# A change to a kernel

A Trainium2 kernel in raw Bass. Each change is traced through the code before it is run; then its result is given, and at the end why.

## The inputs

From the reference program:

~~~python
kernel_name = 'mk_seq_postln_d1_jaxref_r8_bd0da1'
_drawn_inputs = setup_inputs
def setup_inputs(seed: int=0):
    np.random.seed(seed)
    _w = jnp.asarray
    def _L0_attn_setup():
        import jax, jax.numpy as jnp
        import numpy as np
        B, T, D, H = (4, 256, 128, 16)
        HD = D // H
        EPS = 1e-05
        NEG = 10000000000.0
        key = jax.random.key(seed)
        k1, k2, k3 = jax.random.split(key, 3)
        return {'target': jax.random.normal(k1, (B, T, D), dtype=jnp.float32), 'w_qkv': jax.random.normal(k2, (D, 3 * D), dtype=jnp.float32) * 0.02, 'w_proj': jax.random.normal(k3, (D, D), dtype=jnp.float32) * (0.02 / np.sqrt(24.0)), 'b_proj': jnp.zeros((D,), dtype=jnp.float32), 'ln_gamma': jnp.ones((D,), dtype=jnp.float32), 'ln_beta': jnp.zeros((D,), dtype=jnp.float32)}
    _L0_attn_in = _L0_attn_setup()
    def _L0_ffn_setup():
        import jax, jax.numpy as jnp
        import numpy as np
        B, S, D, E, F = (2, 128, 128, 14, 256)
        key = jax.random.key(seed)
        k0, k1, k2, k3 = jax.random.split(key, 4)
        h = jax.random.normal(k0, (B, S, D), jnp.float32)
        gate_w = jax.random.normal(k1, (E, D), jnp.float32) * 0.02
        w1 = jax.random.normal(k2, (E, D, F), jnp.float32) * (1.0 / np.sqrt(D).astype(np.float32))
        b1 = jnp.zeros((E, F), jnp.float32)
        w2 = jax.random.normal(k3, (E, F, D), jnp.float32) * (1.0 / np.sqrt(F).astype(np.float32))
        b2 = jnp.zeros((E, D), jnp.float32)
        return {'h': h, 'gate_w': gate_w, 'w1': w1, 'b1': b1, 'w2': w2, 'b2': b2}
    _L0_ffn_in = _L0_ffn_setup()
    _d = {'L0_attn_target': _L0_attn_in['target'], 'L0_attn_w_qkv': _L0_attn_in['w_qkv'], 'L0_attn_w_proj': _L0_attn_in['w_proj'], 'L0_attn_b_proj': _L0_attn_in['b_proj'], 'L0_attn_ln_gamma': _L0_attn_in['ln_gamma'], 'L0_attn_ln_beta': _L0_attn_in['ln_beta'], 'L0_ffn_gate_w': _L0_ffn_in['gate_w'], 'L0_ffn_w1': _L0_ffn_in['w1'], 'L0_ffn_b1': _L0_ffn_in['b1'], 'L0_ffn_w2': _L0_ffn_in['w2'], 'L0_ffn_b2': _L0_ffn_in['b2']}
    _x0 = _d['L0_attn_target']
    _d['L0_attn_target'] = jax.random.normal(jax.random.fold_in(jax.random.key(seed), 1), (16, 256, 128), dtype=_x0.dtype)
    del _x0
    return _d
def setup_inputs(seed=0):
    import zlib
    import numpy as np
    out = dict(_drawn_inputs(seed))
    spreads = {'L0_attn_b_proj': (0.0, 0.1),
     'L0_attn_ln_gamma': (1.0, 0.2),
     'L0_attn_ln_beta': (0.0, 0.1),
     'L0_ffn_b1': (0.0, 0.349),
     'L0_ffn_b2': (0.0, 0.1)}
    factors = {'L0_attn_w_qkv': 8.0, 'L0_attn_w_proj': 8.0}
    for name, (base, spread) in spreads.items():
        noise = np.random.default_rng([zlib.crc32(name.encode()), seed]).standard_normal(out[name].shape)
        drawn = base * np.exp(spread * noise) if base else spread * noise
        out[name] = jnp.asarray(drawn.astype(out[name].dtype))
    for name, factor in factors.items():
        out[name] = (out[name] * factor).astype(out[name].dtype)
    return out
~~~

## The kernel

This version passes the check below. Parts that the changes do not touch are left out, as marked.

~~~python
from contextlib import ExitStack
import concourse.bass as bass
from concourse import mybir
F32 = mybir.dt.float32
BF16 = mybir.dt.bfloat16
U32 = mybir.dt.uint32
I32 = mybir.dt.int32
ALU = mybir.AluOpType
ACT = mybir.ActivationFunctionType
X = mybir.AxisListType.X
P = 128
H = 16
EPS = 1e-5
NEG = -1e30
def after(eng, sem, count):
    if not isinstance(count, int) or count > 0:
        eng.wait_ge(sem, count)
def transformer_layer(nc, x, w_qkv, w_proj, b_proj, ln_gamma, ln_beta, gate_w, w1, b1, w2, b2, out):
    B, T, D = x.shape
    E, _, F = w1.shape
    HD = D // H
    SCALE = float(HD) ** -0.5
    TT = T // P
# ... lines 24 to 56 left out
    with ExitStack() as ctx:
        def sb(name, shape, dt=F32):
            return ctx.enter_context(nc.sbuf_tensor(name, shape, dt))
        def ps(name, shape, dt=F32):
            return ctx.enter_context(nc.psum_tensor(name, shape, dt))
        def sem(name):
            return ctx.enter_context(nc.semaphore(name))
        ident = sb("ident", [P, P])
# ... lines 65 to 70 left out
        minus_half = sb("minus_half", [P, 4])
        warm = sb("warm", [P, 1])
# ... lines 73 to 134 left out
        x2_all = sb("x2_all", [P, B, TT * D])
# ... lines 136 to 146 left out
        tiles = sb("tiles", [P, E])
        ones_e = sb("ones_e", [P, E])
        tiles_end = sb("tiles_end", [P, E])
        ended = sb("ended", [P, E])
        skip = sb("skip", [P, E])
        skipped = sb("skipped", [P, E])
        n_ended = sb("n_ended", [P, 1])
        n_skipped = sb("n_skipped", [P, 1])
        tile_f = sb("tile_f", [P, 2])
        expert_part = sb("expert_part", [1, LISTED])
        block_part = sb("block_part", [1, LISTED])
        expert_sum = sb("expert_sum", [1, LISTED // XR])
        block_sum = sb("block_sum", [1, LISTED // 2])
# ... lines 160 to 165 stand in the diff
        esum = sb("esum", [P, NT])
        wgt = sb("wgt", [P, NT, 2])
        assert PIECE <= XR + YR
        tile_rows = sb("tile_rows", [P, XR + YR, ROW])
        rows = tile_rows[:, 0:XR]
        y_rows = tile_rows[:, XR:XR + YR]
        pad = tile_rows[:, 0:PIECE]
        rows_t = sb("rows_t", [P, HR, P])
        expert_now = probs[:, :, :].rearrange("p n q -> p (n q)")[:, 0:XR * SIZE].rearrange("p (s n) -> p s n", s=XR)
        hT = sb("hT", [P, HR, FC, P])
        got = [stack[:, :, :, :].rearrange("p r h q -> p (r h q)").bitcast(F32)[:, 0:NT * D].rearrange(
            "p (i d) -> p i d", d=D) for stack in (q_stack, k_stack)]
        late = probs[:, :, :].rearrange("p n q -> p (n q)")
        OUT = 4
        clipped = late[:, 0:2 * CH * D].rearrange("p (c i d) -> p c i d", c=2, d=D)
# ... lines 181 to 189 stand in the diff
        M_both = ps("M", [P, 1024])
        M = [M_both[:, 512 * i:512 * i + 512] for i in range(2)]
        O = ps("O", [P, 512])
        G = ps("G", [P, 512])
        M1_bf = M[1][:, :].bitcast(BF16)
        acc = [None, O, *(S[i // 2][:, (i % 2) * 512:(i % 2) * 512 + CH * D] for i in range(4)), M[0], G]
        first_acc = (G[:, 0:TT * D], M[1][:, 0:TT * D])
        def prepared(t):
            return (S[t][:, 0:T], S[t][:, 512:512 + 2 * T]) if t < 2 else (G[:, 0:T], G[:, 0:2 * T])
        def projected(t):
            return prepared(t)[1]
        hidden = [S[i // FC][:, (i % FC) * 512:(i % FC) * 512 + P] for i in range(2 * FC)]
        wqk_in = sem("wqk_in")
# ... lines 203 to 208 left out
        warmed = sem("warmed")
# ... lines 210 to 284 left out
        padded = sem("padded")
        rows_in = [sem(f"rows_in{i}") for i in range(XR)]
        sent = [sem(f"sent{i}") for i in range(YR)]
        rows_turned = sem("rows_turned")
        rows_copied = sem("rows_copied")
        expert_ready = sem("expert_ready")
        got_in = [sem(f"got_in{i}") for i in range(NCH)]
        minus_mean_done = sem("minus_mean_done")
        acc_done = sem("acc_done")
        diag_done = sem("diag_done")
        clipped_done = sem("clipped_done")
        x3_done = sem("x3_done")
        x3_last = sem("x3_last")
# ... lines 298 to 304 stand in the diff
        gelu_done = sem("gelu_done")
# ... lines 306 to 311 stand in the diff
        out_sent = [sem(f"out_sent{i}") for i in range(OUT)]
        first_in = sem("first_in")
        fin_last = sem("fin_last")
        def run(eng, body):
            for t in range(B + 6):
                body(t, t % R, t // R)
        def run_tiles(eng, body):
            for s in range(TILES + 5):
# ... lines 320 to 327 stand in the diff
                    if 0 <= c - lag < NCH:
                        stage(c - lag, (half - lag) % 2)
            for c in range(NCH + 4):
                body(c, c % 2)
        M_UNITS = [(1, 0, 2), (1, 2, 2), (0, 0, 4), (1, 4, 2), (1, 6, 2), (0, 4, 4)]
        NM = len(M_UNITS)
        assert NP == 8
        SELECTED = (3, 4, 5, 6)
        def s_unit(t, u):
            return (t - 3, u - 2) if u >= 2 else (t - 4, u + NP - 2)
        def pv_quad(t, u):
            return {2: (t - 4, 2), 3: (t - 4, 3), 5: (t - 3, 0), 7: (t - 3, 1)}.get(u)
        def stack_count(t):
            return 16 * 14 * (t // R + 1)
        def wait_apart(eng, sem, count, *more):
            if not isinstance(count, int):
                count = eng.to_reg(count)
            elif count <= 0:
                return
            eng.wait_ge(weights_in, 80)
            for s in (sem, *more):
                eng.wait_ge(s, count)
# ... lines 350 to 353 left out
        def experts_of(eng, turn):
            return eng.value_load(expert_word[0:1, bass.ds(turn, 1)], min_val=0, max_val=(1 << EXPERT_BITS * XR) - 1)
# ... lines 356 to 359 left out
        def _(sp):
# ... lines 361 to 379 left out
            def body(t, r, lap):
                if t + 1 >= R and on(t + 1):
                    after(sp, xT_ready, t + 2 - R)
                    sp.dma_start(xin[:, (r + 1) % R], x_tiles[t + 1]).then_inc(x_in[(r + 1) % R], 16)
                if on(t - 3):
                    after(sp, residuals, 2 * (t - 3 - R + 1))
                    sp.dma_start(xres[:, (r - 3) % R], x_tiles[t - 3]).then_inc(xres_in[(r - 3) % R], 16)
                if on(t):
                    after(sp, s_ready, NP * (t + 1 - R))
# ... lines 389 to 422 left out
                if t == B + 4:
                    sp.wait_ge(iotas, 6)
                    sp.dma_start(sorted_rows[bass.ds(E * REGION, P)], pad[:, 0]).then_inc(padded, 16)
            run(sp, body)
            sp.wait_ge(words_done, 2)
            def blocks_of(i):
                return sp.value_load(block_word[0:1, bass.ds(i, 1)], min_val=0, max_val=(1 << 2 * BLOCK_BITS) - 1)
            first_blocks = [blocks_of(i) for i in range(XR // 2)]
            blocks = [0]
            def load_rows(s, q, turn):
                if is_tile(s):
# ... lines 434 to 443 left out
                    sp.dma_start(rows[:, q], sorted_rows[bass.ds(n * P, P)]).then_inc(rows_in[q], 16)
            run_tiles(sp, load_rows)
            for q in range(YR):
                sp.wait_ge(sent[q], 16 * len(range(q, TILES, YR)))
            by_chunk = results.rearrange("(k p c i) d -> c k p i d", k=2, p=P, i=CH)
            for c in range(NCH):
                if c >= 2:
                    sp.wait_ge(got_in[c - 2], 32)
                if c == 0:
                    for k in range(2):
                        sp.dma_start(got[k][:, 0:TT], by_chunk[c, k, :, 0:TT]).then_inc(first_in, 16)
                    for k in range(2):
                        sp.dma_start(got[k][:, TT:CH], by_chunk[c, k, :, TT:CH]).then_inc(got_in[c], 16)
                else:
# ... lines 458 to 465 stand in the diff
            for i in range(OUT):
                sp.wait_ge(out_sent[i], 16 * len(range(i, NCH, OUT)))
        @block.gpsimd
        def _(pool):
            pool.memset(ident[:, :], 0.0).then_inc(consts, 1)
            pool.memset(minus_half[:, :], -0.5).then_inc(consts, 1)
            pool.wait_ge(consts, 2)
            pool.affine_select(out=ident[:, :], in_=ident[:, :], compare_op=ALU.not_equal, fill=1.0, base=0,
                               pattern=[[-1, P]], channel_multiplier=1).then_inc(consts, 1)
            pool.wait_ge(consts, 3)
            pool.tensor_copy(ident_bf[:, :], ident[:, :]).then_inc(consts, 1)
            pool.memset(zeroed(k_stack[:, 0]), 0).then_inc(keys_zeroed[0], 1)
# ... lines 478 to 508 left out
            def body(t, r, lap):
                for u in range(NP):
                    if u == 4 and on(t - 5):
                        pool.wait_ge(stats2_done, 2 * TT * (t - 4))
                        pool.tensor_scalar(var_eps2[:, :], moments2[:, :, 1], EPS, None, ALU.add).then_inc(var2_done, 1)
                        pool.tensor_scalar(neg_mean2[:, :], moments2[:, :, 0], -1.0, None, ALU.mult).then_inc(var2_done, 1)
                        pool.wait_ge(var2_done, 2 * (t - 4))
                        pool.tensor_tensor(rstd2[:, :], var_eps2[:, :], minus_half[:, 0:TT], ALU.pow).then_inc(rstd2_done, 1)
                        pool.wait_ge(rstd2_done, t - 4)
                        pool.tensor_tensor(centre2[:, :], neg_mean2[:, :], rstd2[:, :], ALU.mult).then_inc(centred2, 1)
# ... lines 519 to 526 left out
                    if u == 6 and on(t - 4):
                        after(pool, ys_done, t - 4)
                        pool.tensor_tensor(x_beta[:, :, :], xres[:, r], beta_all[:, None, :].broadcast_to([P, TT, D]),
                                           ALU.add).then_inc(residuals, 1)
                    if u == 0 and on(t - 5):
                        pool.wait_ge(stats_done, 2 * TT * (t - 4))
                        after(pool, ys_done, t - 5)
                        pool.tensor_scalar(var_eps[:, :], moments[:, :, 1], EPS, None, ALU.add).then_inc(var_done, 1)
                        pool.wait_ge(var_done, t - 4)
                        pool.tensor_tensor(rstd[:, :], var_eps[:, :], minus_half[:, 0:TT], ALU.pow).then_inc(rstd_done, 1)
                    for n in scatters(t, u) if on(t - 6) else ():
# ... lines 538 to 542 left out
                        pool.indirect_dma_start(sorted_rows, bass.IndirectOffsetOnAxis(
                            ap=row_no[:, q * 2 * TT + n:q * 2 * TT + n + 1], axis=0), x2[:, q, n % 2, n // 2], None).then_inc(scattered[q], 16)
                        if t == B + 5 and n == 0:
                            pool.wait_ge(pad_at_done, 1)
                            pool.wait_ge(iotas, 6)
                            pool.indirect_dma_start(sorted_rows, bass.IndirectOffsetOnAxis(ap=pad_at[0:E * PIECES, 0:1], axis=0),
                                                    pad[0:E * PIECES].rearrange("p j d -> p (j d)"), None).then_inc(pieces_sent, 16)
                    if u == (0 if early(t) else 3) and on(t):
# ... lines 551 to 553 left out
                        pool.tensor_tensor(part_l[:, r], rest[:, :, :], part_m[:, r], ALU.subtract).then_inc(l_split, 1)
# ... lines 555 to 560 left out
                    if u == 5 and on(t - 4):
                        if t == 4:
                            pool.wait_ge(weights_in, 80)
                        pool.wait_ge(xres_in[r], 16 * ((t - 4) // R + 1))
                        after(pool, y_ready, t - 4)
                        pool.tensor_tensor(x_bproj[:, :, :], xres[:, r], bproj_all[:, None, :].broadcast_to([P, TT, D]),
                                           ALU.add).then_inc(residuals, 1)
            run(pool, body)
            def send(s, q, turn):
                if is_tile(s - 5):
                    slot = (s - 5) % YR
                    pool.wait_ge(y_biased, s - 4)
                    pool.indirect_dma_start(results, bass.IndirectOffsetOnAxis(ap=y_rows[:, slot, D:ROW].bitcast(U32), axis=0),
# ... lines 574 to 601 stand in the diff
                    if on(s):
                        act.wait_ge(s_ready, NP * s + n + 1)
                        after(act, pv_done, 4 * s - 4 + n // 2 + 1)
                        act.activation(probs[:, n].rearrange("p (a q) -> p a q", a=2),
                                       S[n % 2][:, :].rearrange("p (a q) -> p a q", a=2)[:, :, 0:T + P], ACT.Exp,
                                       scale=SCALE).then_inc(exp_done, 1)
                    if u == 1 and on(t) and t > 2:
                        act.wait_ge(xT_ready, t + 1)
                        act.copy(xT[:, r], G[:, 0:T]).then_inc(xT_copied, 1)
                    if u == (0 if early(t) else 2) and on(t):
                        act.wait_ge(qk_ready, t + 1)
                        if t >= R:
                            act.wait_ge(stacked[r], stack_count(t - R))
# ... lines 615 to 630 left out
                    if u == 3 and on(t - 4):
                        act.wait_ge(pv_done, 4 * (t - 3))
                        after(act, o_turned, 2 * (t - 4))
# ... lines 634 to 638 left out
                    if u == 5 and on(t - 5):
                        act.wait_ge(centred2, t - 4)
                        after(act, scattered[(r - 5) % R], 16 * 2 * TT * ((t - 5) // R))
                        after(act, x2_kept, t - 5)
                        for i in range(TT):
                            last = act.activation(x2[:, (r - 5) % R, 0, i, 0:D], ys[:, i], ACT.Identity, bias=centre2[:, i:i + 1],
                                                  scale=rstd2[:, i:i + 1])
# ... lines 646 to 652 left out
                    if u == 7 and on(t - 2):
                        act.wait_ge(shift_turned, t - 1)
                        after(act, shifted, 32 * (t - 1 - R))
                        act.copy(shift_t[:, (r - 2) % R], M1_bf[0:2 * H * TT, 0:P]).then_inc(shift_copied, 1)
                        if t == 2:
                            act.wait_ge(shift_copied, t - 1)
                            act.dma_start(q_stack[SHIFT:P:TILE, 0], shift_t[0:2 * NP * TT, 0]).then_inc(shifted, 16)
                    if u == 7 and on(t - 5):
                        act.wait_ge(x2_done, t - 4)
                        act.copy(x2[:, (r - 5) % R, 1, :, 0:D], x2[:, (r - 5) % R, 0, :, 0:D]).then_inc(x2_twice, 1)
                        act.copy(x2_all[:, t - 5].rearrange("p (i d) -> p i d", i=TT), x2[:, (r - 5) % R, 0, :, 0:D]).then_inc(x2_kept, 1)
                    if u == 7 and on(t - 3):
                        act.wait_ge(pv_done, 4 * (t - 3) + 2)
# ... lines 666 to 672 stand in the diff
                if is_tile(s):
                    act.wait_ge(rows_turned, s + 1)
                    after(act, h_ready, FC * (s - HR + 1))
                    act.copy(rows_t[:, s % HR], (G, O)[s % 2][:, 0:P]).then_inc(rows_copied, 1)
                if is_tile(s - 2):
                    after(act, layer2_done, s - 2 - HR + 1)
                    for f in range(FC):
                        act.wait_ge(h_ready, FC * (s - 2) + f + 1)
                        act.activation(hT[:, (s - 2) % HR, f], hidden[s % 2 * FC + f], ACT.Gelu,
# ... lines 682 to 688 stand in the diff
                        act.wait_ge(stacked[i], stack_count(B - R + i))
                if 0 <= n < 2 * NT:
# ... lines 691 to 712 stand in the diff
            dve.memset(ones_bf[:, :], 1.0).then_inc(numbered, 1)
            dve.memset(ones_e[:, :], 1.0).then_inc(numbered, 1)
            dve.memset(seen[0], 0.0).then_inc(seen_done, 1)
            for e in range(E):
                dve.memset(expert_no[:, e:e + 1], float(e)).then_inc(numbered, 1)
            dve.wait_ge(xT_ready, 1)
            dve.tensor_copy(xT[:, 0], prepared(0)[0]).then_inc(xT_copied, 1)
            dve.wait_ge(wqk_in, 16)
            for a in range(2):
                last = dve.tensor_copy(wqk[:, :, D // 2 * a:D // 2 * a + D // 2].rearrange("p w (d g) -> p w d g", d=HD),
                                       wqk_raw[:, 0:2 * D].rearrange("p (w g a d) -> p w a d g", w=2, g=NP, a=2)[:, :, a])
            last.then_inc(consts_v, 1)
            def fold_ident():
# ... lines 726 to 729 left out
            def numbers():
                dve.wait_ge(numbered, 2 + E)
                for a in range(2):
                    dve.tensor_scalar(region_bf[TILE * a:TILE * a + TILE, :], expert_no[TILE * a:TILE * a + TILE, :],
                                      float(REGION // P - 1 + 2 * a), None, ALU.mult).then_inc(numbered, 1)
# ... lines 735 to 746 left out
            def split(t, r):
                dve.wait_ge(h_split, t + 1)
                after(dve, l_split, t)
                dve.tensor_tensor(rest[:, :, :], projected(t).rearrange("p (w q) -> p w q", w=2), part_h[:, r],
                                  ALU.subtract).then_inc(rest_left, 1)
# ... lines 752 to 755 left out
            def place_pieces():
# ... lines 757 to 761 left out
                dve.tensor_scalar(piece_skip[:, :], piece_no[:, :], float(REGION - P), None, ALU.mult).then_inc(pieces_placed, 1)
                dve.wait_ge(pieces_placed, 2)
                dve.wait_ge(numbered, 3 + E + 2 + XR + 2)
                dve.scalar_tensor_tensor(out=piece_first[:, :], in0=tile_no[:, :], scalar=float(PIECE), in1=piece_skip[:, :],
                                         op0=ALU.mult, op1=ALU.add).then_inc(pieces_placed, 1)
            def body(t, r, lap):
# ... lines 768 to 786 left out
                def reduce(i):
                    if not on(t - 2):
                        return
                    half, g0, ng = M_UNITS[i]
                    dve.wait_ge(m_ready, NM * (t - 2) + i + 1)
                    if i == 0:
                        after(dve, shift_made, t - 4)
                    dve.tensor_reduce(row_max[:, (r - 2) % R, :, g0:g0 + ng, half],
# ... lines 795 to 797 left out
                def invert_sums(i):
                    dve.wait_ge(o_turned, 2 * (t - 4) + i + 1)
                    dve.reciprocal(inv_sum[:, i], turned_heads(i)[:, :, HD]).then_inc(inverted, 1)
                def normalise_heads(i):
                    dve.wait_ge(inverted, 2 * (t - 4) + i + 1)
                    after(dve, on_turned, t - 4)
                    dve.tensor_tensor(heads[:, i].rearrange("p (h d) -> p h d", h=H), turned_heads(i)[:, :, 0:HD],
                                      inv_sum[:, i, :, None].broadcast_to([P, H, HD]), ALU.mult).then_inc(o_normed, 1)
# ... lines 806 to 809 left out
                def number_rows():
                    dve.wait_ge(rank_read, t - 5)
                    n = (r - 6) % R
                    with nc.allow_low_precision("whole numbers"):
                        dve.tensor_reduce(row_no[:, n * 2 * TT:(n + 1) * 2 * TT],
                                          row_chosen[:, :, :, :].rearrange("p i k e -> p (i k) e"), X, ALU.add).then_inc(row_ready, 1)
# ... lines 816 to 818 left out
                if on(t - 6):
# ... lines 820 to 823 left out
                    dve.tensor_tensor(both[:, q, 0:TT], chosen[:, :, 0], chosen[:, :, 1], ALU.add).then_inc(both_done, 1)
# ... lines 825 to 827 left out
                if on(t - 5):
                    wait_apart(dve, stats_done, (2 * TT) * (t - 5) + TT)
                    for i in range(TT):
                        dve.bn_aggr(moments[:, i], stats[:, i]).then_inc(stats_done, 1)
                if on(t - 6):
                    dve.wait_ge(rank_ready, t - 5)
                    dve.tensor_tensor(row_chosen[:, :, :, :], chosen[:, :, :, :],
                                      O[:, 0:TT * E].rearrange("p (i e) -> p i e", i=TT)[:, :, None, :].broadcast_to([P, TT, 2, E]),
                                      ALU.mult).then_inc(rank_read, 1)
# ... lines 837 to 839 left out
                    with nc.allow_low_precision("counts are small"):
                        dve.tensor_reduce(seen[1 - q], both[:, q].rearrange("p k e -> p e k"), X, ALU.add).then_inc(seen_done, 1)
                        if t == B + 5:
                            dve.tensor_reduce(seen_wide[:, :, :], both[:, q].rearrange("p k e -> p e k")[:, :, None, :].broadcast_to(
                                [P, E, PIECES, TT + 1]), X, ALU.add).then_inc(seen_widened, 1)
                reduce(1)
                if on(t - 5):
                    dve.wait_ge(stats_done, 2 * TT * (t - 4))
                    for i in range(TT):
                        dve.scalar_tensor_tensor(out=yg[:, i], in0=y[:, i], scalar=moments[:, i, 0:1], in1=gamma_all[:, :],
                                                 op0=ALU.subtract, op1=ALU.mult).then_inc(yg_done, 1)
# ... lines 851 to 853 left out
                if on(t - 5):
# ... lines 855 to 857 left out
                    for i in range(TT):
                        last = dve.scalar_tensor_tensor(out=ys[:, i], in0=yg[:, i], scalar=rstd[:, i:i + 1], in1=x_beta[:, i],
                                                        op0=ALU.mult, op1=ALU.add)
# ... lines 861 to 868 left out
                if on(t - 5):
                    after(dve, centred2, t - 5)
                    wait_apart(dve, stats2_done, (2 * TT) * (t - 5) + TT)
                    for i in range(TT):
                        dve.bn_aggr(moments2[:, i], stats2[:, i]).then_inc(stats2_done, 1)
# ... lines 874 to 883 left out
                if on(t - 5):
                    after(dve, scattered[(r - 5) % R], 16 * 2 * TT * ((t - 5) // R))
                    dve.tensor_copy(x2[:, (r - 5) % R, :, :, D].bitcast(U32),
                                    place[:, t - 5].rearrange("p i k -> p k i")).then_inc(placed, 1)
                if on(t - 2):
                    dve.wait_ge(m_reduced, NM * (t - 1))
                    after(dve, shift_turned, t - 4)
                    b = (r - 2) % R
                    dve.tensor_scalar(shift[:, b, 0], row_max[:, b], -1.0, None, ALU.mult).then_inc(shift_hi, 1)
                    dve.wait_ge(shift_hi, t - 1)
                    dve.scalar_tensor_tensor(out=shift[:, b, 1], in0=row_max[:, b], scalar=-1.0, in1=shift[:, b, 0],
                                             op0=ALU.mult, op1=ALU.subtract).then_inc(shift_made, 1)
# ... lines 896 to 903 left out
                if on(t - 4):
                    dve.wait_ge(proj_ready, t - 3)
                    dve.wait_ge(residuals, 2 * (t - 4) + 1)
                    after(dve, yg_done, TT * (t - 4))
                    dve.tensor_tensor(y[:, :, :], G[:, 0:T].rearrange("p (i d) -> p i d", i=TT), x_bproj[:, :, :],
                                      ALU.add).then_inc(y_ready, 1)
            run(dve, body)
            dve.wait_ge(counts_ready, 1)
            dve.tensor_scalar(rounded[:, :], G[:, 0:E], float(P - 1), None, ALU.add).then_inc(table, 1)
            dve.wait_ge(table, 1)
            dve.tensor_scalar(tiles_i[:, :], rounded[:, :], P.bit_length() - 1, None, ALU.arith_shift_right).then_inc(table, 1)
            wait_apart(dve, table, 2)
            dve.tensor_copy(tiles[:, :], tiles_i[:, :]).then_inc(table, 1)
            dve.wait_ge(table, 3)
            dve.tensor_tensor_scan(tiles_end[:, :], ones_e[:, :], tiles[:, :], 0.0, ALU.mult, ALU.add).then_inc(table, 1)
            dve.tensor_scalar(skip[:, :], tiles[:, :], -1.0, float(REGION // P), ALU.mult, ALU.add).then_inc(table, 1)
            dve.wait_ge(top_done, TT * B)
            tv = top_v_all[:, :, :, :].rearrange("p b i k -> p (b i) k")
# ... lines 922 to 928 stand in the diff
            dve.wait_ge(table, 6)
            dve.tensor_tensor(skipped[:, :], ended[:, :], skip[:, :], ALU.mult).then_inc(table, 1)
            dve.tensor_reduce(n_ended[:, :], ended[:, :], X, ALU.add).then_inc(table, 1)
            dve.wait_ge(table, 8)
            dve.tensor_reduce(n_skipped[:, :], skipped[:, :], X, ALU.add).then_inc(table, 1)
            dve.tensor_scalar(tile_f[:, 0:1], n_ended[:, :], float(E - 1), None, ALU.min).then_inc(tile_f_done, 1)
            dve.wait_ge(table, 9)
            dve.tensor_tensor(tile_f[:, 1:2], tile_no[:, :], n_skipped[:, :], ALU.add).then_inc(tile_f_done, 1)
            dve.wait_ge(tile_turned, 1)
            dve.tensor_tensor(expert_part[:, :].rearrange("p (i q) -> p i q", q=XR),
                              G[0:1, 0:LISTED].rearrange("p (i q) -> p i q", q=XR),
                              expert_unit[:, None, :].broadcast_to([1, LISTED // XR, XR]), ALU.mult).then_inc(tile_parts, 1)
            dve.scalar_tensor_tensor(out=block_part[:, :].rearrange("p (i q) -> p i q", q=2),
                                     in0=G[0:1, P:P + LISTED].rearrange("p (i q) -> p i q", q=2), scalar=float(E * (REGION // P)),
                                     in1=block_unit[:, None, :].broadcast_to([1, LISTED // 2, 2]),
                                     op0=ALU.min, op1=ALU.mult).then_inc(tile_parts, 1)
            dve.wait_ge(tile_parts, 2)
            dve.tensor_reduce(expert_sum[:, :], expert_part[:, :].rearrange("p (i q) -> p i q", q=XR), X, ALU.add).then_inc(tile_sums, 1)
            dve.tensor_reduce(block_sum[:, :], block_part[:, :].rearrange("p (i q) -> p i q", q=2), X, ALU.add).then_inc(tile_sums, 1)
            dve.wait_ge(tile_sums, 2)
            dve.tensor_copy(expert_word[:, :], expert_sum[:, :]).then_inc(words_done, 1)
# ... lines 950 to 958 stand in the diff
            dve.wait_ge(pv_done, 4 * B)
            word = [0]
            def layers(s, q, turn):
                if is_tile(s):
                    if q == 0:
                        word[0] = experts_of(dve, turn)
                    e = expert(word[0], q)
                    after(dve, y_biased, s - XR + 1)
                    dve.tensor_copy(expert_now[:, q], experts[:, bass.ds(e * SIZE, SIZE)]).then_inc(expert_ready, 1)
                if is_tile(s - 1):
                    after(dve, sent[(s - 1) % YR], 16 * ((s - 1) // YR))
                    dve.wait_ge(rows_turned, s)
                    dve.tensor_copy(y_rows[:, (s - 1) % YR, D:ROW].bitcast(U32),
                                    rows[:, (s - 1) % XR, D:ROW].bitcast(U32)).then_inc(ids_copied, 1)
                if is_tile(s - 5):
                    dve.wait_ge(layer2_done, s - 4)
                    dve.tensor_tensor(y_rows[:, (s - 5) % YR, 0:D], M[(s - 5) % 2][:, 0:D], expert_now[:, (s - 5) % XR, AT_B2:AT_W2],
                                      ALU.add).then_inc(y_biased, 1)
            run_tiles(dve, layers)
            def clip(c, half):
                after(dve, x3_done, c - 1)
                if c == 0:
                    for i in range(2):
                        dve.wait_ge(acc_done, i + 1)
                        dve.tensor_scalar(clipped[:, half, TT * i:TT * i + TT], first_acc[i].rearrange("p (i d) -> p i d", d=D), 100.0, -100.0,
                                          ALU.min, ALU.max).then_inc(clipped_done, 1)
                else:
# ... lines 986 to 1026 stand in the diff
            def scores(t, r, s, n):
                after(pe, exp_done, NP * s + n - 1)
                if n == 0:
                    pe.wait_ge(shifted, 32 * (s + 1))
                    if t == 3:
                        pe.wait_ge(numbered, 2 + E + 2 + XR + 2)
                        pe.wait_ge(rest_left, 2)
                b = s % R
                for half, at, nq in ((0, 0, T), (1, T, P)):
                    for a in range(2):
                        rows = slice(TILE * a, TILE * a + TILE)
                        last = pe.matmul(S[n % 2][:, 512 * a + at:512 * a + at + nq], k_stack[rows, b, n, half * P:half * P + P],
                                         q_stack[rows, b, n, T - nq:T], start=(half == 0), stop=True, skip_group_check=True)
# ... lines 1040 to 1047 left out
            def maxima(t, r, i):
                half, g0, ng = M_UNITS[i]
                keys = P * (half + 1)
# ... lines 1051 to 1060 left out
                after(pe, m_reduced, NM * (t - 2) + i)
                for j in range(ng):
                    for a in range(2):
                        rows = slice(TILE * a, TILE * a + TILE)
                        pe.matmul(M[a][:, j * keys:j * keys + keys], q_stack[rows, b, g0 + j, half * P:half * P + P],
# ... lines 1066 to 1073 left out
            def values(t, r, s, k):
                after(pe, masked, len(SELECTED) * s + len([n for n in SELECTED if n <= 2 * k + 1]))
# ... lines 1076 to 1080 left out
                if k % 2 == 0:
                    after(pe, o_copied, 2 * s + k // 2)
                b = s % R
                at = (k % 2) * T
                for half, of, nq in ((0, 0, T), (1, T, P)):
                    for j in range(4):
                        h = 4 * k + j
                        last = pe.matmul(O[32 * j:32 * j + 32, at + T - nq:at + T], v_aug[:, b, half, h],
                                         probs[:, h // 2, (h % 2) * (T + P) + of:(h % 2) * (T + P) + of + nq],
                                         start=(half == 0), stop=(half == 1), skip_group_check=True)
                last.then_inc(pv_done, 1)
            def turn_heads(t, i):
                for k in range(4):
                    last = pe.transpose(G[:, k * P:k * P + P], heads_t[:, k, i * P:i * P + P], ident[:, :])
                last.then_inc(o_turned, 1)
            def turn_x(t, r, lap):
# ... lines 1097 to 1101 left out
                for i in range(TT):
                    last = pe.transpose(prepared(t)[0][:, i * P:i * P + P], xin[:, r, i], ident[:, :])
# ... lines 1104 to 1111 left out
            def body(t, r, lap):
                for u in range(NP):
# ... lines 1114 to 1129 left out
                    if u == 0 and t <= 2:
                        project(t, r)
                        if t == 1:
                            turn_x(2, 2, 0)
                            pe.wait_ge(weights_in, 80)
                            pe.transpose(M[0][:, 0:E], gate_raw[:, :], ident[0:E, 0:E]).then_inc(gate_turned, 1)
# ... lines 1136 to 1188 left out
                    if u == 6 and on(t - 5):
# ... lines 1190 to 1192 left out
                        after(pe, index_done, TT * (t - 5))
                        for i in range(TT):
                            last = pe.transpose(M[0][:, i * P:i * P + P], x2[:, (r - 5) % R, 0, i, 0:D], ident[:, :])
                        last.then_inc(x2T_ready, 1)
                    if u == 6 and on(t - 4):
                        pe.wait_ge(o_normed, 2 * (t - 3))
                        for i in range(TT):
                            last = pe.transpose(G[:, i * P:i * P + P], heads[:, i], ident[:, :])
# ... lines 1201 to 1208 left out
            for w in range(2):
                last = pe.transpose(G[0:1, w * P:w * P + P], tile_f[:, w:w + 1], ident[:, :])
# ... lines 1211 to 1216 left out
            def layers(s, q, turn):
                if is_tile(s):
                    pe.wait_ge(rows_in[q], 16 * (turn + 1))
                    after(pe, rows_copied, s - 1)
                    pe.transpose((G, O)[s % 2][:, 0:P], rows[:, q, 0:D], ident[:, :]).then_inc(rows_turned, 1)
                if is_tile(s - 2):
                    pe.wait_ge(rows_copied, s - 1)
                    pe.wait_ge(expert_ready, s - 1)
                    after(pe, gelu_done, FC * (s - 3))
# ... lines 1226 to 1228 left out
                if is_tile(s - 4):
                    pe.wait_ge(gelu_done, FC * (s - 3))
                    after(pe, y_biased, s - 5)
# ... lines 1232 to 1238 left out
            def residual(to, b, nb):
                pe.matmul(to, ident[:, :], x2_all[:, b:b + nb, :].rearrange("p b n -> p (b n)"), start=True, stop=False,
                          skip_group_check=True)
            pe.wait_ge(rows_copied, TILES)
            residual(first_acc[0], 0, 1)
            residual(acc[1][:, :], 2, 2)
            pe.wait_ge(gelu_done, FC * TILES)
            for c in range(2, NCH - 2):
                residual(acc[c][:, :], 2 * c, 2)
            pe.wait_ge(y_biased, TILES)
            residual(first_acc[1], 1, 1)
            residual(acc[NCH - 2][:, :], 2 * (NCH - 2), 2)
            pe.wait_ge(diag_done, 2 * NT)
            for c in range(NCH):
                if c == 2:
                    pe.wait_ge(clipped_done, 1)
                    residual(acc[NCH - 1][:, :], 2 * (NCH - 1), 2)
                for i in range(CH):
                    if i == 0 or (c == 0 and i == TT):
                        pe.wait_ge(first_in if c == 0 and i == 0 else got_in[c], 32)
                    n = CH * c + i
# ... lines 1260 to 1262 left out
                    if i == CH - 1 or (c == 0 and i == TT - 1):
# ... lines 1264 to 1285 left out
~~~

## The check

Each version is built for the chip and then run in the instruction-level simulator with its race detector on. The run must end, and the outputs must be finite and agree with the reference within bounds. A version can fail by a data race, a semaphore race, a deadlock, NaN or inf, wrong values, a read of memory that it has not written, or a refusal by the build. The simulator fills memory that was never written with NaN and refuses most reads of bytes that still belong to an earlier tile.

## Change 1, to the kernel above

~~~diff
--- before.py
+++ after.py
@@ -160,6 +160,7 @@
         expert_word = sb("expert_word", [1, LISTED // XR], I32)
         block_word = sb("block_word", [1, LISTED // 2], I32)
         CH = 2 * TT
+        STEPS = 5
         NCH = NT // CH
         diff = sb("diff", [P, NT])
         exp2 = sb("exp2", [P, NT])
@@ -181,9 +182,11 @@
         fin = late[:, 2 * CH * D:(2 + OUT) * CH * D].rearrange("p (c i d) -> p c i d", c=OUT, d=D)
         minus_mean = sb("minus_mean", [P, 2, CH])
         stats3 = sb("stats3", [P, CH, 6])
-        moments3 = sb("moments3", [P, CH, 2])
+        moments3 = sb("moments3", [P, 2, CH, 2])
+        var_eps3 = sb("var_eps3", [P, 2, CH])
         root3 = sb("root3", [P, 2, CH])
-        eps = sb("eps", [P, 1])
+        inverse3 = sb("inverse3", [P, CH])
+        half_root3 = sb("half_root3", [P, CH])
         neg_mean3 = sb("neg_mean3", [P, 2, CH])
         rstd3 = sb("rstd3", [P, 2, CH])
         S = [ps(f"S{i}", [P, 1024]) for i in range(2)]
@@ -298,7 +301,6 @@
         negated = sem("negated")
         stats3_done = sem("stats3_done")
         ids_copied = sem("ids_copied")
-        diff_done = sem("diff_done")
         exp2_done = sem("exp2_done")
         wt = sem("wt")
         h_ready = sem("h_ready")
@@ -306,6 +308,7 @@
         y_biased = sem("y_biased")
         layer2_done = sem("layer2_done")
         moe_aggr = sem("moe_aggr")
+        moe_var = sem("moe_var")
         moe_root = sem("moe_root")
         moe_rstd = sem("moe_rstd")
         fin_done = sem("fin_done")
@@ -320,8 +323,6 @@
                 body(s, s % XR, s // XR)
         def x3(c, i):
             return x2_all[:, 2 * c + i // TT, (i % TT) * D:(i % TT) * D + D]
-        def rows_of(c):
-            return x2_all[:, bass.ts(c, 2), :].rearrange("p b (i d) -> p (b i) d", d=D)
         def run_chunks(eng, *stages):
             def body(c, half):
                 for lag, stage in stages:
@@ -458,8 +459,9 @@
                     for k in range(2):
                         sp.dma_start(got[k][:, bass.ts(c, CH)], by_chunk[c, k]).then_inc(got_in[c], 16)
             def store(c, half):
-                wait_apart(sp, fin_done, c + 1)
-                if c == NCH - 1:
+                if c < NCH - 1:
+                    wait_apart(sp, fin_done, c + 1)
+                else:
                     sp.wait_ge(fin_last, 1)
                 sp.dma_start(out_chunks[c], fin[:, c % OUT]).then_inc(out_sent[c % OUT], 16)
             run_chunks(sp, (4, store))
@@ -574,28 +576,31 @@
                                             y_rows[:, slot, 0:D], None, bounds_check=2 * N - 1, oob_is_err=False).then_inc(sent[slot], 16)
             run_tiles(pool, send)
             def add_up(c, half):
-                residual = rows_of(c)
-                first, end = 0, CH if c < NCH - 2 else TT
+                residual = x2_all[:, bass.ts(c, 2), :].rearrange("p b (i d) -> p (b i) d", d=D)
+                first = 0
                 if c == 0:
                     pool.wait_ge(clipped_done, 1)
                     pool.tensor_tensor(residual[:, 0:TT], clipped[:, half, 0:TT], residual[:, 0:TT], ALU.add)
                     first = TT
-                if c < NCH - 1:
-                    pool.wait_ge(clipped_done, c + 2)
-                    pool.tensor_tensor(residual[:, first:end], clipped[:, half, first:end], residual[:, first:end],
-                                       ALU.add).then_inc(x3_done, 1)
-            def scale_mean(c, half):
-                if c < NCH - 2:
-                    after(pool, fin_done, c - 1)
-                    pool.wait_ge(moe_rstd, c + 1)
-                    pool.wait_ge(negated, c + 1)
-                    pool.tensor_tensor(minus_mean[:, half], neg_mean3[:, half], rstd3[:, half], ALU.mult).then_inc(minus_mean_done, 1)
-            run_chunks(pool, (1, add_up), (3, scale_mean))
+                end = CH - 1 if c < NCH - 2 else TT
+                if c == NCH - 1:
+                    return
+                pool.wait_ge(clipped_done, c + 2)
+                pool.tensor_tensor(residual[:, first:end], clipped[:, half, first:end], residual[:, first:end], ALU.add).then_inc(x3_done, 1)
+            def invert(c, half):
+                if c >= NCH - 2:
+                    return
+                after(pool, fin_done, c - 1)
+                pool.wait_ge(moe_var, c + 1)
+                pool.tensor_tensor(rstd3[:, half], var_eps3[:, half], minus_half[:, :], ALU.pow).then_inc(moe_rstd, 1)
+                wait_apart(pool, moe_rstd, c + 1)
+                pool.wait_ge(negated, c + 1)
+                pool.tensor_tensor(minus_mean[:, half], neg_mean3[:, half], rstd3[:, half], ALU.mult).then_inc(minus_mean_done, 1)
+            run_chunks(pool, (1, add_up), (2, invert))
         @block.scalar
         def _(act):
             act.wait_ge(consts, 4)
             act.activation(warm[:, :], minus_half[:, 0:1], ACT.Exp).then_inc(warmed, 1)
-            act.activation(eps[:, :], minus_half[:, 0:1], ACT.Copy, scale=-2 * EPS).then_inc(warmed, 1)
             def body(t, r, lap):
                 for u in range(NP):
                     s, n = s_unit(t, u)
@@ -666,7 +671,7 @@
                         after(act, o_turned, 2 * (t - 3))
                         act.copy(heads_t[:, 0:2], O[:, :].rearrange("p (k q) -> p k q", k=2)).then_inc(o_copied, 1)
             run(act, body)
-            act.wait_ge(diff_done, 1)
+            act.wait_ge(wt, 1)
             act.activation(exp2[:, :], diff[:, :], ACT.Exp).then_inc(exp2_done, 1)
             act.activation(warm[:, :], minus_half[:, 0:1], ACT.Gelu).then_inc(warmed, 1)
             def layers(s, q, turn):
@@ -682,7 +687,7 @@
                                        bias=expert_now[:, (s - 2) % XR, AT_B1 + f:AT_B1 + f + 1]).then_inc(gelu_done, 1)
                 n = s - XR
                 if n == 0:
-                    act.wait_ge(wt, 3)
+                    act.wait_ge(wt, 4)
                     act.wait_ge(pv_done, 4 * B)
                     act.wait_ge(v_ready, B)
                     for i in range(R):
@@ -691,22 +696,27 @@
                     act.activation(diag[:, n], ident[:, :], ACT.Copy, scale=wgt[:, n // 2, n % 2:n % 2 + 1]).then_inc(diag_done, 1)
             run_tiles(act, layers)
             def finish(c, half):
+                if c == NCH - 1:
+                    return
                 if c < NCH - 2:
                     act.wait_ge(minus_mean_done, c + 1)
                 else:
-                    act.wait_ge(moe_rstd, 2 * c - (NCH - 2) + 2)
+                    act.wait_ge(moe_rstd, NCH - 2 + STEPS)
                 after(act, out_sent[c % OUT], 16 * (c // OUT))
-                for i in range(CH if c < NCH - 1 else TT):
+                for i in range(CH):
                     last = act.activation(fin[:, c % OUT, i], x3(c, i), ACT.Identity, bias=minus_mean[:, half, i:i + 1],
                                           scale=rstd3[:, half, i:i + 1])
                 last.then_inc(fin_done, 1)
-            def root(c, half):
+            def negate(c, half):
+                if c >= NCH - 2:
+                    act.wait_ge(moe_var, c + 1)
+                    act.activation(root3[:, half], var_eps3[:, half], ACT.Sqrt).then_inc(moe_root, 1)
+                    return
                 act.wait_ge(moe_aggr, c + 1)
-                after(act, moe_rstd, c - 1)
-                act.activation(root3[:, half], moments3[:, :, 1], ACT.Sqrt, bias=eps[:, 0:1]).then_inc(moe_root, 1)
-            act.wait_ge(warmed, 3)
-            act.activation(warm[:, :], eps[:, :], ACT.Sqrt).then_inc(warmed, 1)
-            run_chunks(act, (2, root), (3, finish))
+                after(act, minus_mean_done, c - 1)
+                act.mul(neg_mean3[:, half], moments3[:, half, :, 0], -1.0).then_inc(negated, 1)
+            act.activation(warm[:, :], ident[:, 0:1], ACT.Sqrt).then_inc(warmed, 1)
+            run_chunks(act, (2, negate), (3, finish))
         @block.vector
         def _(dve):
             dve.memset(zeroed(q_stack[:, 0]), 0).then_inc(queries_zeroed[0], 1)
@@ -922,7 +932,7 @@
             dve.wait_ge(counts_ready, 2)
             dve.wait_ge(pieces_placed, 3)
             dve.tensor_tensor(pad_at[0:E * PIECES], O[0:E * PIECES, 0:1], piece_first[0:E * PIECES], ALU.add).then_inc(pad_at_done, 1)
-            dve.tensor_tensor(diff[:, :], tv[:, :, 1], tv[:, :, 0], ALU.subtract).then_inc(diff_done, 1)
+            dve.tensor_tensor(diff[:, :], tv[:, :, 1], tv[:, :, 0], ALU.subtract).then_inc(wt, 1)
             dve.wait_ge(table, 5)
             dve.wait_ge(numbered, 3 + E + 2 + XR + 2)
             dve.tensor_scalar(ended[:, :], tiles_end[:, :], tile_no[:, 0:1], None, ALU.is_le).then_inc(table, 1)
@@ -950,9 +960,9 @@
             dve.tensor_copy(block_word[:, :], block_sum[:, :]).then_inc(words_done, 1)
             dve.wait_ge(exp2_done, 1)
             dve.tensor_scalar(esum[:, :], exp2[:, :], 1.0, None, ALU.add).then_inc(wt, 1)
-            dve.wait_ge(wt, 1)
+            dve.wait_ge(wt, 2)
             dve.reciprocal(wgt[:, :, 0], esum[:, :]).then_inc(wt, 1)
-            dve.wait_ge(wt, 2)
+            dve.wait_ge(wt, 3)
             dve.tensor_tensor(wgt[:, :, 1], wgt[:, :, 0], exp2[:, :], ALU.mult).then_inc(wt, 1)
             dve.wait_ge(words_done, 2)
             dve.wait_ge(experts_in, 16 * (3 * E + FC))
@@ -986,41 +996,58 @@
                     dve.wait_ge(acc_done, c + 2)
                     dve.tensor_scalar(clipped[:, half], acc[c][:, :].rearrange("p (i d) -> p i d", d=D), 100.0, -100.0,
                                       ALU.min, ALU.max).then_inc(clipped_done, 1)
+                wait_apart(dve, clipped_done, c + 2)
+                if c < NCH - 2:
+                    dve.tensor_tensor(x3(c, CH - 1), clipped[:, half, CH - 1], x3(c, CH - 1), ALU.add).then_inc(x3_last, 1)
             def measure(c, half):
-                residual = rows_of(c)
-                first = CH if c < NCH - 2 else TT if c == NCH - 2 else 0
-                if first < CH:
+                first = CH - 1
+                if c >= NCH - 2:
+                    first = TT if c == NCH - 2 else 0
+                    residual = x2_all[:, bass.ts(c, 2), :].rearrange("p b (i d) -> p (b i) d", d=D)[:, first:CH]
                     dve.wait_ge(clipped_done, c + 2)
-                    dve.tensor_tensor(residual[:, first:CH], clipped[:, half, first:CH], residual[:, first:CH], ALU.add).then_inc(x3_last, 1)
-                    dve.wait_ge(x3_last, c - (NCH - 2) + 1)
-                if first > 0:
-                    dve.wait_ge(x3_done, c + 1)
-                for i in range(CH):
+                    dve.tensor_tensor(residual, clipped[:, half, first:CH], residual, ALU.add).then_inc(x3_last, 1)
+                wait_apart(dve, x3_last, c + 1)
+                for i in reversed(range(CH)):
+                    if i == first - 1:
+                        dve.wait_ge(x3_done, c + 1)
                     last = dve.bn_stats(stats3[:, i], x3(c, i))
                 last.then_inc(stats3_done, 1)
                 wait_apart(dve, stats3_done, c + 1)
-                after(dve, moe_root, c)
+                if c < NCH - 1:
+                    after(dve, negated, c)
                 for i in range(CH):
-                    last = dve.bn_aggr(moments3[:, i], stats3[:, i])
+                    last = dve.bn_aggr(moments3[:, half, i], stats3[:, i])
                 last.then_inc(moe_aggr, 1)
                 dve.wait_ge(moe_aggr, c + 1)
-                after(dve, minus_mean_done, c - 1)
-                dve.tensor_scalar(neg_mean3[:, half], moments3[:, :, 0], -1.0, None, ALU.mult).then_inc(negated, 1)
-            def invert(c, half):
-                dve.wait_ge(moe_root, c + 1)
+                after(dve, minus_mean_done, min(c, NCH - 2) - 1)
+                dve.tensor_scalar(var_eps3[:, half], moments3[:, half, :, 1], EPS, None, ALU.add).then_inc(moe_var, 1)
+            def invert_last(c, half):
+                done = NCH - 2 + STEPS * (c - (NCH - 2))
+                dve.wait_ge(moe_root, c - (NCH - 2) + 1)
+                dve.wait_ge(minus_mean_done, NCH - 2)
+                dve.reciprocal(inverse3[:, :], root3[:, half]).then_inc(moe_rstd, 1)
+                dve.wait_ge(moe_rstd, done + 1)
+                dve.scalar_tensor_tensor(out=half_root3[:, :], in0=inverse3[:, :], scalar=0.5, in1=var_eps3[:, half],
+                                         op0=ALU.mult, op1=ALU.mult).then_inc(moe_rstd, 1)
+                dve.wait_ge(moe_rstd, done + 2)
+                dve.scalar_tensor_tensor(out=inverse3[:, :], in0=root3[:, half], scalar=0.5, in1=half_root3[:, :],
+                                         op0=ALU.mult, op1=ALU.add).then_inc(moe_rstd, 1)
+                dve.wait_ge(moe_rstd, done + 3)
                 after(dve, fin_done, c - 1)
-                dve.reciprocal(rstd3[:, half], root3[:, half]).then_inc(moe_rstd, 1)
-                if c >= NCH - 2:
-                    dve.wait_ge(moe_rstd, 2 * c - (NCH - 2) + 1)
-                    dve.wait_ge(negated, c + 1)
-                    dve.tensor_tensor(minus_mean[:, half], neg_mean3[:, half], rstd3[:, half], ALU.mult).then_inc(moe_rstd, 1)
-                if c == NCH - 1:
+                dve.reciprocal(rstd3[:, half], inverse3[:, :]).then_inc(moe_rstd, 1)
+                dve.wait_ge(moe_rstd, done + 4)
+                if c == NCH - 2:
+                    dve.scalar_tensor_tensor(out=minus_mean[:, half], in0=moments3[:, half, :, 0], scalar=-1.0, in1=rstd3[:, half],
+                                             op0=ALU.mult, op1=ALU.mult).then_inc(moe_rstd, 1)
+                else:
                     dve.wait_ge(out_sent[c % OUT], 16 * (c // OUT))
-                    for i in range(TT, CH):
-                        last = dve.tensor_scalar(fin[:, c % OUT, i], x3(c, i), moments3[:, i, 0:1], rstd3[:, half, i:i + 1],
+                    for i in range(CH):
+                        last = dve.tensor_scalar(fin[:, c % OUT, i], x3(c, i), moments3[:, half, i, 0:1], rstd3[:, half, i:i + 1],
                                                  ALU.subtract, ALU.mult)
                     last.then_inc(fin_last, 1)
-            run_chunks(dve, (1, clip), (3, invert), (2, measure))
+            run_chunks(dve, (1, clip), (2, measure))
+            for c in (NCH - 2, NCH - 1):
+                invert_last(c, c % 2)
         @block.tensor
         def _(pe):
             pe.wait_ge(consts, 4)
~~~

### Trace

1. Hunks in order.
 - `STEPS = 5` is a Python count.
 - `moments3` gains a half axis. `var_eps3` [P,2,CH], `inverse3` and `half_root3` [P,CH] are new. `eps` goes.
 - `diff_done` goes and its increment moves to `wt`. `moe_var` is new. `rows_of` is inlined.
 - `store` waits `fin_done` for c < NCH - 1, and otherwise `fin_last`.
 - Pool: `add_up` covers fewer rows, and `invert` replaces `scale_mean` (writes `rstd3`, `minus_mean`; reads `var_eps3`, `neg_mean3`).
 - ACT: the `eps` write is removed, `wt` counts shift by one, `finish` returns at the last chunk, and `negate` replaces `root`.
 - DVE: `clip` adds the last row (`x3_last`), `measure` is reordered and writes `var_eps3`, and `invert_last` runs after the loop.

2. Sizes: B = 16, TT = 2, so NT = 32, CH = 4, NCH = 8. `run_chunks` gives chunk c the half c % 2. DVE runs clip(0); clip(1), measure(0); ... clip(7), measure(6); measure(7); then invert_last(6), invert_last(7). Pool at trip k runs add_up(k-1), invert(k-2). ACT at trip k runs negate(k-2), finish(k-3). The new buffers add about a hundred bytes per partition at most, so no space sum is needed.

3. Does `wt` still count right? diff brings 1, and ACT's Exp waits 1. `esum` brings 2, the reciprocal waits 2 and brings 3, the product waits 3 and brings 4, and ACT's diag waits 4. All increments are on DVE, and `esum` itself follows `exp2_done`. The counts agree.

4. Who adds each row? For c = 0, clipped_done is 2 after clip. Pool adds rows 0:2, then 2:3. DVE adds row 3 after `wait_apart(dve, clipped_done, c + 2)`. For c = 3, pool adds 0:3 and DVE adds row 3. For c = 6, pool adds 0:2, and DVE adds 2:4 in measure. For c = 7, pool returns and DVE adds 0:4. No row is added twice or missed. `x3_last` reaches 6 from clip, then 7 and 8 from measure, matching `wait_apart(dve, x3_last, c + 1)`. `x3_done` reaches 7.

5. Do the statistics read finished rows? The loop goes i = 3, 2, 1, 0. For c < 6, row 3 needs only `x3_last`, and at i = 2 the line `dve.wait_ge(x3_done, c + 1)` covers the rest. For c = 6 the wait falls at i = 1, after rows 3 and 2. For c = 7, first - 1 is -1, no pool wait is made, and all four rows are DVE's own. Pool's first add for c = 0 has no increment, but the Trainium skill states that each Q7 core is strict FIFO, and both adds use the same partitions. This is ordered.

6. Can clip overwrite `clipped` early? clip(c) waits `x3_done` c - 1, which covers add_up(c-2). DVE's own read in clip(c-2) was awaited by measure(c-2) through `x3_last`. For clip(7), x3_done ≥ 6 covers add_up(5). Safe.

7. `moments3[:, half]`: measure(c) waits negated ≥ c for c < 7, covering negate(c-2). For c = 7 nothing new is waited for, but measure(6) waited negated ≥ 6, which is negate(5), the last reader of half 1. ACT negate(c) writes `neg_mean3[half]` after minus_mean_done ≥ c - 1, so invert(c-2) has read it. Both close.

8. `var_eps3[:, half]` is written by DVE at the end of measure(c) and read by pool's pow in invert(c) for c < 6, and by ACT's Sqrt and `invert_last` for c ≥ 6. The guard is `after(dve, minus_mean_done, min(c, NCH - 2) - 1)`. Pool increments `minus_mean_done` once per invert, so a value v means invert(0..v-1) are done.
 - c = 2: needs invert(0), value 1; guard is 1.
 - c = 5: needs invert(3), value 4; guard is 4.
 - c = 6: needs invert(4), value 5; guard is min(6, 6) - 1 = 5.
 - c = 7: half 1 was last read by invert(5), so value 6 is needed; guard is min(7, 6) - 1 = 5.
 At the last trip the guard stops at invert(4).

9. Does anything else order invert(5)'s pow before that write?
 - clip(7) waits x3_done ≥ 6, measure(6) x3_done ≥ 7. The seventh is add_up(6), which pool issues at trip 7 before invert(5). It proves nothing about the later pow.
 - measure(6) waits negated ≥ 6. negate(5) waits moe_aggr ≥ 6 and minus_mean_done ≥ 4, and before it ACT ran finish(3), needing minus_mean_done ≥ 4. Neither reaches invert(5).
 - acc_done ≥ 9 comes from PE, whose printed waits are `got_in`, `first_in`, `diag_done` and `clipped_done`. SP's loads wait on `got_in`. Some PE lines are left out; none printed ties to `moe_rstd` or `minus_mean_done`.
 - `dve.wait_ge(minus_mean_done, NCH - 2)` sits in `invert_last`, after measure(7) has already written.
 So none of these ties the pow to DVE's write. The read of `var_eps3[:, 1]` by pool and the write by DVE are unordered.

10. Remaining places.
 - `moe_rstd`: pool brings 6. invert_last(6) first waits minus_mean_done ≥ 6, so no mixed increments; its five steps bring 7 to 11. finish(6) waits 6 + 5 = 11. invert_last(7) starts from done = 11 and waits 12 to 15.
 - `rstd3[:, half]` in invert_last(6) waits fin_done ≥ 5, in (7) fin_done ≥ 6, covering finish(4) and finish(5). `minus_mean[:, 0]` follows the first of these.
 - `fin_done` reaches 7; store(7) waits `fin_last`. `fin[:, 3]` for c = 7 waits out_sent[3] ≥ 16.
 - The Newton step gives 0.5·root + 0.5·v/root, whose reciprocal is the wanted scale. `minus_half` is [P,4], matching CH.
 - The Sqrt warm-up reads `ident`, covered by `act.wait_ge(consts, 4)` at ACT's start.
 - Cycle check: invert(c) needs finish(c-2); finish(c) follows negate(c+1), whose own waits ask for no more than measure(c+1) and invert(c-1). No ring forms.

11. Weighing: row coverage, moments and the final Newton chain hold together. The one gap is measure(7)'s write of `var_eps3[:, 1]`, guarded one count short against invert(5). Values may well come out right on a timely schedule, but the accesses are unordered, which a race detector reports. The forecast is a data race between Pool's read and DVE's write.

Verdict before the run: it fails with a data race (chance of passing: 6 in 100).

### Result

The version failed with a data race.

~~~text
RaceCondition: Single-core race (core 0)
WRITE(var_eps3) without proper synchronization with prior op READ(var_eps3) which is Pool instruction #464, but this WRITE is only synchronized with Pool instructions through #463.
Prior Instruction I-3047 :  PL TensorTensor wait:S[moe_var]>=6 out=[dt.float32@rstd3_set+4:[[8, 128], [1, 4]]] in=[dt.float32@var_eps3_set+4:[[8, 128], [1, 4]], dt.float32@minus_half_set:[[4, 128], [1, 4]]] op=AluOpType.pow  update:S[moe_rstd]++1
Current Instruction I-7540 : DVE TensorScalarPtr wait:S[minus_mean_done]>=5 out=[dt.float32@var_eps3_set+4:[[8, 128], [1, 4]]] in=[dt.float32@moments3_set+9:[[16, 128], [2, 4]], 0.00001] op0=AluOpType.add reverse0=False op1=AluOpType.bypass reverse1=False apply_transpose=False is_tensor_scalar_addr=False is_scalar_tensor_tensor=False is_tensor_tensor_scan=False negate_second_output=False  update:S[moe_var]++1
~~~

## Trying a fix

Steps 8 and 9 found this. The message's DVE write, held at `minus_mean_done` >= 5, is `measure(7)` writing `var_eps3[:, 1]`; Pool #464, held at `moe_var` >= 6, is the pow of `invert(5)`. The guard must ask for 6, so the cap in `min(c, NCH - 2) - 1` has to go.

~~~diff
--- before.py
+++ after.py
@@ -1020,5 +1020,5 @@
                 last.then_inc(moe_aggr, 1)
                 dve.wait_ge(moe_aggr, c + 1)
-                after(dve, minus_mean_done, min(c, NCH - 2) - 1)
+                after(dve, minus_mean_done, c - 1)
                 dve.tensor_scalar(var_eps3[:, half], moments3[:, half, :, 1], EPS, None, ALU.add).then_inc(moe_var, 1)
             def invert_last(c, half):
~~~

`c - 1` gives 6 at chunk 7 and leaves chunks 0 to 6 as they were. The sixth `minus_mean_done` comes from `invert(5)` after its wait on its own pow, so the write follows the read. Pool makes exactly six increments, and `invert(5)` needs only `finish(3)`, `moe_var` 6 and `negated` 6, none of which needs `measure(7)`, so no deadlock forms. The remaining risk is a second fault in the new tail or in a left-out line. Chance of passing: 90 in 100.

The patched version passed the check.

The run confirms the cure: no race, deadlock or wrong value was found; the patched version was not run on a chip. The count 6 also covers the product behind the pow, where `moe_rstd` at 6 would do. "`invert(5)` needs only" is false: in Pool's order it also follows `add_up(6)`, which waits for `clipped_done` 8. `clip(6)`, whose increment brings the count to 8, comes before `measure(7)` in DVE's order, so no deadlock forms.

## Why change 1 failed

The deciding rule is in the code: a reuse of a half two chunks later must be ordered after its last read, here by the last reader's count. Before the change, the variance stayed in `moments3`, read by ACT's Sqrt and guarded by `after(dve, moe_root, c)`, with no cap at the tail.

A chip could be harmed (not run): the engines synchronise only through semaphores, per the Trainium skill's architecture page. A late pow would take chunk 7's variance for chunk 5.

The trace in hindsight. The forecast was right by the right cause. Steps 8 and 9 decided it, and both conclusions hold. Step 9's list of PE's printed waits is short, though: before its chunk loop PE also waits on `rows_copied`, `gelu_done` and `y_biased`, none of which depends on `invert(5)`.

The counts recompute: `x3_last` 8, `x3_done` 7, `wt` 4, `moe_rstd` 11 and 15, `fin_done` 7.

Step 9 had left one doubt, the unprinted PE lines behind `acc_done`. The message settles it: DVE was synchronised with Pool only up to the instruction before the pow, so no hidden path reached it. The patched version passed, so no second fault lay behind this one in the check.

To carry over. When a double-buffered guard is capped with `min` for a tail handled by another engine, evaluate it at the last chunk and compare it with the count of that half's last reader, two chunks earlier.
